# A change to a kernel

A Trainium2 kernel in raw Bass. Each change is traced through the code before it is run; then its result is given, and at the end why.

## The inputs

From the reference program:

~~~python
kernel_name = 'mk_xattn_ffn_d1_seqx_r8_9e6e47'
~~~

The reference program's inputs, by name, type and shape:

~~~text
x: float32 [16, 128, 256]
fside_S2_0: float32 [128]
ctx_2048: float32 [16, 128, 256]
L0_xattn_k: float32 [16, 256]
L0_ffn_Wg: float32 [16, 256]
L0_ffn_W1: float32 [16, 176, 256]
L0_ffn_W3: float32 [16, 176, 256]
L0_ffn_W2: float32 [16, 256, 176]
L0_ffn_Ws1: float32 [352, 256]
L0_ffn_Ws3: float32 [352, 256]
L0_ffn_Ws2: float32 [256, 352]
~~~

## The kernel

This version passes the check below. Parts that the changes do not touch are left out, as marked.

~~~python
from contextlib import ExitStack
import numpy as np
import concourse.bass as bass
from concourse import mybir
ALU = mybir.AluOpType
ACT = mybir.ActivationFunctionType
AX_X = mybir.AxisListType.X
F32 = mybir.dt.float32
BF16 = mybir.dt.bfloat16
I32 = mybir.dt.int32
U32 = mybir.dt.uint32
P = 128
B, D, L = 16, 128, 256
H, C = 16, 8
HH = H // 2
UNITS = B * D // P
LB = L // P
KV = HH * P
EPS = 1e-5
E, TOPK, G = 16, 4, 4
# ... lines 21 to 24 left out
NSH = 2
TOK = B * D
REGION = TOK + P
TILES = TOK * TOPK // P + E
ROW = L + 2 * E
SW = NSH * INTER
CHUNKS = tuple((c, min(P, SW - c)) for c in range(0, SW, P))
GT = 4
GROUPS = UNITS // GT
BATCHES = 2
TB = UNITS // BATCHES
ROUTE0 = TB + 2
# ... lines 37 to 49 stand in the diff
        def sem(name):
            return ctx.enter_context(nc.semaphore(name))
        bank = [ctx.enter_context(nc.psum_tensor(f"bank{i}", [P, 512], F32)) for i in range(8)]
        w13 = sb("w13", [P, E, LB, 2 * INTER])
        ws13 = sb("ws13", [P, LB, 2, SW])
        ws2 = sb("ws2", [P, len(CHUNKS), L])
        w2 = sb("w2", [HI, E, 2, L])
        wg = sb("wg", [P, LB, E])
        toep = sb("toep", [P, H, L])
        ctx_rep = sb("ctx_rep", [P, 2, HH, L])
        kv = sb("kv", [P, 2, LB, KV])
        prod = sb("prod", [P, 4, 2, L])
# ... lines 62 to 68 left out
        resid = sb("resid", [P, UNITS, L])
        rows = sb("rows", [P, UNITS, ROW])
        xn_tr_all = sb("xn_tr_all", [P, UNITS, LB, P])
        logits = sb("logits", [P, UNITS, E])
        st1 = sb("st1", [P, 2, 16])
        st2 = sb("st2", [P, 2, 16])
        ident = sb("ident", [P, P])
        sum_i = sb("sum_i", [P, 2, 32])
        blocks = sb("blocks", [P, P])
        skip_w = sb("skip_w", [P, 2, P])
        bias_c = sb("bias_c", [P, 2])
        neg_half = sb("neg_half", [P, 1])
        before = sb("before", [P, P], BF16)
        ones = sb("ones", [P, P], BF16)
        low = sb("low", [P, G, G])
        io_e = sb("io_e", [P, E])
        io_tok = sb("io_tok", [P, UNITS])
# ... lines 86 to 91 stand in the diff
        sel_bf = sb("sel_bf", [P, UNITS, E], BF16)
        slot_i = sb("slot_i", [P, UNITS, TOPK], I32)
# ... lines 94 to 99 stand in the diff
        late = w13[:, E - LATE:E, :, :].rearrange("p e b n -> p (e b n)")
        tmp = [late, ctx_rep[:].rearrange("p q h l -> p (q h l)")]
        wide_m = kv_flat[0:1, 2048:2048 + TILES * E].rearrange("p (t e) -> p t e", e=E)
        meta = kv_flat[0:1, 2048 + TILES * E:2048 + TILES * (E + 6)].rearrange("p (i t) -> p i t", i=6)
        tf = toep[:].rearrange("p h l -> p (h l)")
        cut = [0]
        def carve(n):
            cut[0] += n
            return tf[:, cut[0] - n:cut[0]]
        xg = [carve(ROW) for _ in range(DEPTH)]
        x_tr = [carve(L).rearrange("p (b n) -> p b n", b=LB) for _ in range(2)]
        act1 = [carve(INTER) for _ in range(2)]
        hid = [carve(INTER) for _ in range(2)]
        hid_tr = [carve(2 * P)[0:HI, :].rearrange("p (b n) -> p b n", b=2) for _ in range(2)]
        y_sb = [carve(L) for _ in range(DEPTH)]
        gate_c = [carve(2) for _ in range(DEPTH)]
        act_s = [kv_flat[:, 3 * GT * P:4 * GT * P], prod[:, 0, :, :].rearrange("p h l -> p (h l)")]
# ... lines 117 to 127 stand in the diff
        tr_ps = bank[6][:, 0:L].rearrange("p (b n) -> p b n", b=LB)
        xn_ps = bank[7][:, 0:L].rearrange("p (b n) -> p b n", b=LB)
        logit_ps = bank[7][:, 0:E]
        rank_ps = [bank[i][:, at:at + TB * E].rearrange("p (t e) -> p t e", e=E) for i, at in ((5, 256), (6, 0))]
        count_ps = bank[6][:, 256:256 + UNITS * E].rearrange("p (t e) -> p t e", e=E)
        up_ps = [bank[i][:, 0:2 * INTER] for i in (0, 1)]
        ht_ps = [bank[i][0:HI, 0:2 * P].rearrange("p (b n) -> p b n", b=2) for i in (2, 3)]
        dn_ps = [bank[i][:, 0:L] for i in (4, 5)]
        xt_ps = [bank[i][:, 0:L].rearrange("p (b n) -> p b n", b=LB) for i in (6, 7)]
        wait_taken = sem("wait_taken")
        k_in, k_zero, toep_in = sem("k_in"), sem("k_zero"), [sem(f"toep_in{n}") for n in range(4)]
        bias_in, wg_in, wsh_in, w_in = sem("bias_in"), sem("wg_in"), sem("wsh_in"), sem("w_in")
        x0_in, x_in = sem("x0_in"), [sem("x_in0"), sem("x_in1")]
        ctr_in, cn_in, cr_in = ([sem(f"{n}{q}") for q in range(2)] for n in ("ctx_tr_in", "ctx_n_in", "ctx_rep_in"))
        const = sem("const")
        skipw_ready, sums_ready = sem("skipw_ready"), sem("sums_ready")
        s1a, s1b, s1c, s1d = sem("bn1"), sem("mean1"), sem("vareps1"), sem("rstd1")
        v_ready, vc_ready, vt_ps, vt_ready = sem("v_ready"), sem("vc_ready"), sem("vt_ps"), sem("vt_ready")
        kv0_ready, kv1_ready = sem("kv0_ready"), sem("kv1_ready")
        conv_done, prod_ready, even_done, sum_done = sem("conv_done"), sem("prod_ready"), sem("even_done"), sem("sum_done")
        g_done, skip_ready, xa_ready, resid_ready = sem("g_done"), sem("skip_ready"), sem("xa_ready"), sem("resid_ready")
        s2a, s2b, s2c, s2d, s2e = sem("bn2"), sem("mean2"), sem("vareps2"), sem("rstd2"), sem("shift2")
        xn_ready, row_ready, xt_done, xnt_ready, xnt_all = (
            sem("xn_ready"), sem("row_ready"), sem("xt_done"), sem("xnt_ready"), sem("xnt_all"))
        logits_done, logits_ready = sem("logits_done"), sem("logits_ready")
        r = sem("route_step")
        counted, pad_ready = sem("counted"), sem("pad_ready")
        mx_sub, exp_done, sel_ready, rank_done, slots_ready, map_ready = (
            sem("mx_sub"), sem("exp_done"), sem("sel_ready"), sem("rank_done"), sem("slots_ready"), sem("map_ready"))
        scattered, padded = sem("scattered"), sem("padded")
        s_up, s_silu, s_hid, s_down = sem("shared_up"), sem("shared_silu"), sem("shared_hid"), sem("shared_down")
        rows_in = [sem(f"rows_in{b}") for b in range(DEPTH)]
        xtr_ps, xtr_ready, up_done, silu_done, hid_ready, ht_done, htr_ready, dn_done = (
            sem("xtr_ps"), sem("xtr_ready"), sem("up_done"), sem("silu_done"), sem("hid_ready"), sem("ht_done"),
# ... lines 162 to 171 stand in the diff
            return bass.AP(part.tensor, part.offset + P - 1, [list(part.ap[0]), [P, LB], [-1, P]])
        def at_least(eng, s, n):
            if isinstance(n, int) and n <= 0:
                return
            eng.wait_ge(s, n)
        def part(eng):
            eng.sem_inc(wait_taken, 1)
        def units(eng, step, between):
            for u in range(4):
                step(u, u % 2, u // 2 + 1 + u % 2, u == 0, False)
            with eng.Fori(2, ROUTE0 // 2) as it:
                step(it * 2, 0, it + 1, False, False)
                step(it * 2 + 1, 1, it + 2, False, False)
            for u in range(ROUTE0, UNITS):
                between(u)
                step(u, u % 2, u // 2 + 1 + u % 2, False, u == UNITS - 1)
            between(UNITS)
        def routed(eng, step):
            for t in range(2 * DEPTH):
                step(t, t % DEPTH, t // DEPTH)
            with eng.Fori(2, TILES // DEPTH - 1) as it:
                for b in range(DEPTH):
                    step(it * DEPTH + b, b, it)
            for b in range(DEPTH):
# ... lines 196 to 202 stand in the diff
                late = not (isinstance(u, int) and u < 2)
                if late:
                    sp.dma_start(resid[:, bass.ds(u, 1), :].rearrange("p a l -> p (a l)"),
                                 x_d[bass.ds(u, 1)].rearrange("a p l -> (a p) l")).then_inc(x_in[q], 16)
                    sp.wait_ge(kv0_ready, u - 1)
                    sp.wait_ge(kv1_ready, u - 1)
                if what in ("tr", None):
                    sp.dma_start(ctx_tr[:, q, :, :].rearrange("p b n -> p (b n)"),
                                 ctxt_d[bass.ds(u, 1)].rearrange("a p n -> (a p) n")).then_inc(ctr_in[q], 16)
                if late:
                    sp.wait_ge(skip_ready, u - 1)
                    sp.wait_ge(vc_ready, u - 1)
                if what in ("n", None):
                    sp.dma_start(ctx_n[:, q, :],
                                 ctx_d[bass.ds(u, 1)].rearrange("a p l -> (a p) l")).then_inc(cn_in[q], 16)
                if late:
                    sp.wait_ge(prod_ready, (u - 1) * 4)
                src = ctxr_d[bass.ds(u, 1)].rearrange("a g n -> (a g) n")
                src = src.unsqueeze(1).to_broadcast([2 * C, C, HH * L])
                if what in ("rep", None):
                    sp.dma_start(ctx_rep[:, q, :, :].rearrange("p h l -> p (h l)"), src).then_inc(cr_in[q], 16)
            def load_expert(e, landed):
                sp.dma_start(w13[:, bass.ds(e, 1), :, :].rearrange("p a b n -> p (a b n)"),
                             w13_d[:, bass.ds(e, 1), :, :].rearrange("p a b n -> p (a b n)")).then_inc(landed, 16)
                sp.dma_start(w2[:, bass.ds(e, 1), :, :].rearrange("p a b n -> p (a b n)"),
                             w2_d[:, bass.ds(e, 1), :, :].rearrange("p a b n -> p (a b n)")).then_inc(landed, 16)
            sp.dma_start(resid[:, 0:2, :], x_d[0:2].rearrange("u p l -> p u l")).then_inc(x0_in, 16)
# ... lines 230 to 235 left out
            def load_toep(q):
                for part in range(2):
                    h = q * HH + part * HH // 2
                    first = kpad_d[h:h + HH // 2, 0:L]
                    window = bass.AP(first.tensor, first.offset, [[1, P], [3 * P, HH // 2], [1, L]])
# ... lines 241 to 249 left out
            with sp.Fori(1, (E - LATE) // 2) as it:
                load(it * 2, 0)
                load_expert(it * 2, w_in)
                load(it * 2 + 1, 1)
                load_expert(it * 2 + 1, w_in)
# ... lines 255 to 257 left out
                    sp.dma_start(ws13[:], ws13_d).then_inc(wsh_in, 16)
                elif u == E - LATE + 1:
                    sp.dma_start(ws2[:, 0:2, :], ws2_d[0:2 * P].rearrange("(c p) l -> p c l", p=P)).then_inc(wsh_in, 16)
                    sp.dma_start(ws2[0:SW - 2 * P, 2, :], ws2_d[2 * P:]).then_inc(wsh_in, 16)
                else:
                    load_expert(u - (E - LATE + 2), w_in)
            sp.wait_ge(slots_ready, 1)
            with sp.Fori(E - LATE, E) as e:
                load_expert(e, w_in)
            sp.wait_ge(pad_ready, 1)
            with sp.Fori(0, E) as e:
# ... lines 269 to 274 stand in the diff
            def gather(t, b, before):
                if tail_tile(t):
                    at = sp.value_load(tile_row[0:1, t:t + 1], min_val=0, max_val=E * REGION)
                    sp.dma_start(rows[:, b, :], rows_d[bass.ds(at, P)]).then_inc(tail_in[b], 16)
                    return
                if not (isinstance(t, int) and t < DEPTH):
                    sp.wait_ge(xtr_ps, t - (DEPTH - 1))
# ... lines 282 to 311 stand in the diff
            def copy_v(u, q):
                act.wait_ge(vt_ps, u + 1)
                if not (isinstance(u, int) and u < 2):
                    act.wait_ge(kv0_ready, u - 1)
                    act.wait_ge(kv1_ready, u - 1)
                nc.scalar.activation(v_tr[:, q, :, :], tr_ps, ACT.Copy).then_inc(vt_ready, 1)
            def normal(u, q):
                act.wait_ge(s2e, u + 1)
                if not (isinstance(u, int) and u < 2):
                    act.wait_ge(xt_done, u - 1)
                part(act)
                nc.scalar.activation(xn[:, q, :], resid[:, bass.ds(u, 1), :].rearrange("p a l -> p (a l)"),
                                     ACT.Identity, bias=st2[:, q, 10:11], scale=st2[:, q, 9:10]).then_inc(xn_ready, 1)
                nc.scalar.activation(rows[:, bass.ds(u, 1), 0:L].rearrange("p a l -> p (a l)"),
                                     resid[:, bass.ds(u, 1), :].rearrange("p a l -> p (a l)"),
                                     ACT.Identity, bias=st2[:, q, 10:11], scale=st2[:, q, 9:10]).then_inc(row_ready, 1)
            def copy_xn(u, q):
                act.wait_ge(xt_done, u + 1)
                if not (isinstance(u, int) and u < 2):
                    act.wait_ge(logits_done, u - 1)
                nc.scalar.activation(xn_tr[:, q, :, :], xn_ps, ACT.Copy).then_inc(xnt_ready, 1)
                nc.scalar.activation(xn_tr_all[:, bass.ds(u, 1), :, :].rearrange("p a b n -> p (a b) n"), xn_ps,
                                     ACT.Copy).then_inc(xnt_all, 1)
            def copy_logits(u):
                act.wait_ge(logits_done, u + 1)
                part(act)
                nc.scalar.activation(logits[:, bass.ds(u, 1), :].rearrange("p a e -> p (a e)"), logit_ps,
                                     ACT.Copy).then_inc(logits_ready, 1)
            def step(u, q, landed, first, last):
                second = not (isinstance(u, int) and u < 2)
# ... lines 342 to 350 left out
            def exponentials(b):
                act.wait_ge(mx_sub, b + 1)
                nc.scalar.activation(tmp[b][:, TB * E:2 * TB * E], tmp[b][:, 0:TB * E], ACT.Exp).then_inc(exp_done, 1)
# ... lines 354 to 357 left out
            def src_tr(w, p):
                if not (isinstance(w, int) and w < 2):
# ... lines 360 to 362 left out
            def silu(w, p):
                act.wait_ge(up_done, w + 1)
                if not (isinstance(w, int) and w < 2):
                    act.wait_ge(hid_ready, w - 1)
                nc.scalar.activation(act1[p], up_ps[p][:, 0:INTER], ACT.Silu).then_inc(silu_done, 1)
            def store_y(t, p, b, before):
                act.wait_ge(dn_done, t + 1)
                at_least(act, y_sent[b], before * 16)
                nc.scalar.activation(y_sb[b], dn_ps[p], ACT.Copy).then_inc(y_ready, 1)
# ... lines 372 to 392 left out
            def routed_step(t, b, before):
                p = b % 2
                silu(t, p)
                if not (isinstance(t, int) and t == TILES - 1):
                    src_tr(t + 1, 1 - p)
                if not (isinstance(t, int) and t < 2):
                    store_y(t - 2, p, (b - 2) % DEPTH, before if b >= 2 else before - 1)
            routed(act, routed_step)
            store_y(TILES - 2, 0, DEPTH - 2, TILES // DEPTH - 1)
            store_y(TILES - 1, 1, DEPTH - 1, TILES // DEPTH - 1)
        @block.gpsimd
        def _(pool):
            n = [0]
            def done(ins):
                n[0] += 1
                ins.then_inc(const, 1)
                pool.wait_ge(const, n[0])
            nc.gpsimd.memset(zeros, 0.0).then_inc(k_zero, 1)
            done(nc.gpsimd.memset(neg_half[:], -0.5))
            done(nc.gpsimd.memset(ident[:], 0.0))
            done(nc.gpsimd.affine_select(out=ident[:], in_=ident[:], compare_op=ALU.not_equal, fill=1.0, base=0,
                                         pattern=[[-1, P]], channel_multiplier=1))
            done(nc.gpsimd.memset(sum_i[:], 0.0))
            done(nc.gpsimd.memset(blocks[:], 1.0))
            bv = blocks[:].rearrange("p (n j) -> p n j", j=C)
            done(nc.gpsimd.affine_select(out=bv, in_=bv, compare_op=ALU.is_ge, fill=0.0, base=0,
                                         pattern=[[-C, P // C], [0, C]], channel_multiplier=1))
            done(nc.gpsimd.affine_select(out=bv, in_=bv, compare_op=ALU.is_ge, fill=0.0, base=C - 1,
                                         pattern=[[C, P // C], [0, C]], channel_multiplier=-1))
# ... lines 422 to 424 left out
            def v_ctx(u, q, landed):
                pool.wait_ge(v_ready, u + 1)
                if not (isinstance(u, int) and u < 2):
                    pool.wait_ge(resid_ready, u - 1)
                pool.wait_ge(cn_in[q], landed * 16)
                nc.gpsimd.tensor_tensor(vc[:, q, :].rearrange("p (b n) -> p b n", b=LB), v_forward(q),
                                        ctx_n[:, q, :].rearrange("p (b n) -> p b n", b=LB), ALU.mult).then_inc(vc_ready, 1)
            def kv_block1(u, q, landed):
                pool.wait_ge(vt_ready, u + 1)
                if not (isinstance(u, int) and u < 2):
                    pool.wait_ge(conv_done, 4 * (u - 1))
                pool.wait_ge(ctr_in[q], landed * 16)
                nc.gpsimd.tensor_tensor(
                    kv[:, q, 1, :].rearrange("p (g i j) -> p g i j", i=C, j=C),
                    v_tr[:, q, 1, :].rearrange("p (g i) -> p g i", i=C).unsqueeze(3).to_broadcast([P, 2 * HH, C, C]),
                    ctx_tr[:, q, 1, :].rearrange("p (g j) -> p g j", j=C).unsqueeze(2).to_broadcast([P, 2 * HH, C, C]),
                    ALU.mult).then_inc(kv1_ready, 1)
            def x_work(u, q):
                pool.wait_ge(xa_ready, u + 1)
                pool.wait_ge(skip_ready, u + 1)
                rv = resid[:, bass.ds(u, 1), :].rearrange("p a l -> p (a l)")
                nc.gpsimd.tensor_tensor(rv, rv, skip[:, q, :], ALU.add).then_inc(resid_ready, 1)
# ... lines 447 to 460 left out
            def scatter(u):
                pool.wait_ge(slots_ready, u // TB + 1)
                pool.wait_ge(row_ready, u + 1)
                for k in range(TOPK):
                    pool.indirect_dma_start(
                        rows_d, bass.IndirectOffsetOnAxis(ap=slot_i[:, u, k:k + 1].bitcast(U32), axis=0),
                        rows[:, u, :], None).then_inc(scattered, 16)
            def routing_constants():
                done(nc.gpsimd.memset(ones[:], 1.0))
                done(nc.gpsimd.affine_select(out=before[:], in_=ones[:], compare_op=ALU.is_gt, fill=0.0, base=0,
                                             pattern=[[1, P]], channel_multiplier=-1))
                done(nc.gpsimd.memset(low[:], 1.0))
                done(nc.gpsimd.affine_select(out=low[:], in_=low[:], compare_op=ALU.is_gt, fill=0.0, base=0,
                                             pattern=[[1, G], [-1, G]], channel_multiplier=0))
                exact = dict(allow_small_or_imprecise_dtypes=True)
                done(nc.gpsimd.iota(io_e[:], [[1, E]], base=0, channel_multiplier=0, **exact))
                done(nc.gpsimd.iota(io_tok[:], [[P, UNITS]], base=0, channel_multiplier=1, **exact))
# ... lines 478 to 485 stand in the diff
                    routing_constants()
                if u >= SCATTER0:
                    scatter(u - SCATTER0)
            v_stats(0, 0)
            kv_block1(0, 0, 1)
            v_ctx(0, 0, 1)
            units(pool, step, between)
            x_work(UNITS - 1, 1)
# ... lines 494 to 516 stand in the diff
                return resid[:, bass.ds(u, 1), :].rearrange("p a l -> p (a l)")
            def stats1(u, q, landed):
                if isinstance(u, int) and u < 2:
                    dve.wait_ge(x0_in, 16)
                else:
                    dve.wait_ge(x_in[q], (landed - 1) * 16)
                    part(dve)
                nc.vector.bn_stats(st1[:, q, 0:6], tile(u)).then_inc(s1a, 1)
                dve.wait_ge(s1a, u + 1)
                part(dve)
                nc.vector.bn_aggr(st1[:, q, 6:8], st1[:, q, 0:6]).then_inc(s1b, 1)
                dve.wait_ge(s1b, u + 1)
                nc.vector.tensor_scalar(st1[:, q, 8:9], st1[:, q, 7:8], EPS, None, ALU.add).then_inc(s1c, 1)
            def norm1(u, q):
                dve.wait_ge(s1d, u + 1)
                if not (isinstance(u, int) and u < 2):
                    dve.wait_ge(vt_ps, u - 1)
                    dve.wait_ge(vc_ready, u - 1)
                nc.vector.tensor_scalar(v_forward(q), tile(u).rearrange("p (b n) -> p b n", b=LB), st1[:, q, 6:7], st1[:, q, 9:10],
                                        ALU.subtract, ALU.mult).then_inc(v_ready, 1)
            def kv_block0(u, q, landed):
                dve.wait_ge(ctr_in[q], landed * 16)
                dve.wait_ge(vt_ready, u + 1)
                if not (isinstance(u, int) and u < 2):
                    dve.wait_ge(conv_done, 4 * (u - 1))
                nc.vector.tensor_tensor(
                    kv[:, q, 0, :].rearrange("p (g i j) -> p g i j", i=C, j=C),
                    v_tr[:, q, 0, :].rearrange("p (g i) -> p g i", i=C).unsqueeze(3).to_broadcast([P, 2 * HH, C, C]),
                    ctx_tr[:, q, 0, :].rearrange("p (g j) -> p g j", j=C).unsqueeze(2).to_broadcast([P, 2 * HH, C, C]),
                    ALU.mult).then_inc(kv0_ready, 1)
            def product(u, q, g, landed, first):
# ... lines 548 to 553 left out
                nc.vector.tensor_tensor(prod[:, g, :, :], y_ps[g], ctx_rep[:, q, h0:h0 + 3:2, :],
                                        ALU.mult).then_inc(prod_ready, 1)
            def add_x(u, q):
                dve.wait_ge(sum_done, u + 1)
                nc.vector.tensor_tensor(tile(u), o_ps, tile(u), ALU.add).then_inc(xa_ready, 1)
            def skip_term(u, q):
                dve.wait_ge(g_done, u + 1)
                if not (isinstance(u, int) and u < 2):
                    dve.wait_ge(resid_ready, u - 1)
                nc.vector.tensor_tensor(skip[:, q, :], g_ps, ctx_n[:, q, :], ALU.mult).then_inc(skip_ready, 1)
            def stats2(u, q):
# ... lines 565 to 568 left out
                if not (isinstance(u, int) and u < 2):
# ... lines 570 to 573 left out
                nc.vector.tensor_scalar(st2[:, q, 8:9], st2[:, q, 7:8], EPS, None, ALU.add).then_inc(s2c, 1)
            def shift2(u, q):
                dve.wait_ge(s2d, u + 1)
                nc.vector.scalar_tensor_tensor(st2[:, q, 10:11], st2[:, q, 6:7], -1.0, st2[:, q, 9:10],
                                               ALU.mult, ALU.mult).then_inc(s2e, 1)
            def step(u, q, landed, first, last):
# ... lines 580 to 583 left out
                if isinstance(u, int) and u >= ROUTE0:
# ... lines 585 to 588 left out
                if first:
                    dve.wait_ge(bias_in, 16)
                    dve.wait_ge(const, C_BLOCKS)
                    for i in range(2):
                        nc.vector.tensor_scalar(skip_w[:, i, :], blocks[:], bias_c[:, i:i + 1], None, ALU.mult
                                                ).then_inc(skipw_ready, 1)
                if isinstance(u, int) and u == ROUTE0 + 3:
# ... lines 596 to 603 left out
                if isinstance(u, int) and u >= ROUTE0:
# ... lines 605 to 610 left out
            dve.wait_ge(const, C_SUM)
            for par in range(2):
                nc.vector.tensor_reduce(sum_i[:, par, 16 * par:16 * par + 16].rearrange("p (b j) -> p b j", j=C),
                                        ident[:].rearrange("p (b i j) -> p b j i", b=2, i=C), AX_X, ALU.add
# ... lines 615 to 617 left out
            def then(ins):
                n[0] += 1
                ins.then_inc(r, 1)
                dve.wait_ge(r, n[0])
            NE = TB * E
            def flat(b, i):
                return tmp[b][:, i * NE:(i + 1) * NE]
            def te(b, i):
                return flat(b, i).rearrange("p (t e) -> p t e", e=E)
# ... lines 627 to 630 left out
            def onehot(b):
                return tmp[b][:, 12 * NE:16 * NE].rearrange("p (t k e) -> p t k e", t=TB, k=TOPK)
            def wide(b):
                return tmp[b][:, 16 * NE:20 * NE]
            def tiles_of(b):
                return slice(b * TB, (b + 1) * TB)
            def less_max(b):
                lg = logits[:, tiles_of(b), :]
                mx = small(b, 0, TB)
                dve.wait_ge(logits_ready, (b + 1) * TB)
                then(nc.vector.tensor_reduce(mx, lg, AX_X, ALU.max))
                nc.vector.tensor_tensor(te(b, 0), lg, mx.unsqueeze(2).to_broadcast([P, TB, E]),
                                        ALU.subtract).then_inc(mx_sub, 1)
            def scores(b):
                total, part_of = small(b, TB, TB), small(b, 2 * TB, TB)
                dve.wait_ge(exp_done, b + 1)
                then(nc.vector.tensor_reduce(total, te(b, 1), AX_X, ALU.add))
                then(nc.vector.reciprocal(part_of, total))
                then(nc.vector.tensor_tensor(te(b, 3), te(b, 1), part_of.unsqueeze(2).to_broadcast([P, TB, E]),
                                             ALU.mult))
            def groups(b):
                best = small(b, 32, TB * G)
                then(nc.vector.tensor_reduce(best, flat(b, 3).rearrange("p (n i) -> p n i", i=GE), AX_X, ALU.max))
                gm = best.rearrange("p (t g) -> p t g", g=G)
                other = gm.unsqueeze(2).to_broadcast([P, TB, G, G])
                own = gm.unsqueeze(3).to_broadcast([P, TB, G, G])
                then(nc.vector.tensor_tensor(tgg(b, 4), other, own, ALU.is_equal))
                then(nc.vector.tensor_tensor(tgg(b, 5), other, own, ALU.is_gt))
                dve.wait_ge(const, C_ALL)
                then(nc.vector.tensor_tensor(tgg(b, 4), tgg(b, 4), low[:].unsqueeze(1).to_broadcast([P, TB, G, G]),
                                             ALU.mult))
                then(nc.vector.tensor_tensor(tgg(b, 5), tgg(b, 4), tgg(b, 5), ALU.add))
            def keep_groups(b):
                rank, top = small(b, 64, TB * G), small(b, 96, TB * G)
                then(nc.vector.tensor_reduce(rank, flat(b, 5).rearrange("p (n o) -> p n o", o=G), AX_X, ALU.add))
                then(nc.vector.tensor_scalar(top, rank, TOP_G - 0.5, None, ALU.is_lt))
                kept = top.unsqueeze(2).to_broadcast([P, TB * G, GE])
                ng = lambda i: flat(b, i).rearrange("p (n i) -> p n i", i=GE)
                then(nc.vector.tensor_tensor(ng(4), ng(3), kept, ALU.mult))
                then(nc.vector.scalar_tensor_tensor(ng(5), kept, -1.0, ng(4), ALU.add, ALU.add))
            def choose(b):
                for t in range(TB):
                    last = nc.vector.max(top8[:, b * TB + t, :], te(b, 5)[:, t, :])
                then(last)
                for t in range(TB):
                    last = nc.vector.max_index(top_i[:, b * TB + t, :], top8[:, b * TB + t, :], te(b, 5)[:, t, :])
                then(last)
            def choices(b):
                idx_f = small(b, 128, TB * TOPK).rearrange("p (t k) -> p t k", k=TOPK)
                then(nc.vector.tensor_copy(idx_f, top_i[:, tiles_of(b), 0:TOPK]))
                then(nc.vector.tensor_tensor(onehot(b), idx_f.unsqueeze(3).to_broadcast([P, TB, TOPK, E]),
                                             io_e[:].unsqueeze(1).unsqueeze(1).to_broadcast([P, TB, TOPK, E]),
                                             ALU.is_equal))
            def marks(b):
                then(nc.vector.tensor_tensor(te(b, 4), onehot(b)[:, :, 0, :], onehot(b)[:, :, 1, :], ALU.add))
                then(nc.vector.tensor_tensor(te(b, 6), onehot(b)[:, :, 2, :], onehot(b)[:, :, 3, :], ALU.add))
                then(nc.vector.tensor_tensor(te(b, 7), te(b, 4), te(b, 6), ALU.add))
                nc.vector.tensor_copy(sel_bf[:, tiles_of(b), :], te(b, 7)).then_inc(sel_ready, 1)
# ... lines 689 to 700 stand in the diff
                                             io_reg[:].unsqueeze(1).to_broadcast([P, TB, E]), ALU.add))
            def slots(b):
                wv = wide(b).rearrange("p (t k e) -> p t k e", k=TOPK, e=E)
                then(nc.vector.tensor_tensor(wv, onehot(b), te(b, 2).unsqueeze(2).to_broadcast([P, TB, TOPK, E]),
                                             ALU.mult))
                slot_f = small(b, 160, TB * TOPK)
                then(nc.vector.tensor_reduce(slot_f, wide(b).rearrange("p (n e) -> p n e", e=E), AX_X, ALU.add))
                nc.vector.tensor_copy(slot_i[:, tiles_of(b), :].rearrange("p t k -> p (t k)"), slot_f
                                      ).then_inc(slots_ready, 1)
            cnt, tiles_e = meta[:, 0, 0:E], meta[:, 0, E:2 * E]
            upto = [meta[:, 1, 0:E], meta[:, 1, E:2 * E]]
            def rows_per_expert():
                dve.wait_ge(counted, 1)
                then(nc.vector.tensor_reduce(cnt, count_ps[0:1].rearrange("p t e -> p e t"), AX_X, ALU.add))
                nc.vector.tensor_tensor(pad_at[:], cnt, io_reg[0:1, :], ALU.add).then_inc(pad_ready, 1)
            def tiles_per_expert():
                jj = wide_m[:, 0:E, :]
                then(nc.vector.tensor_tensor(jj, cnt.unsqueeze(2).to_broadcast([1, E, E]),
                                             io_j[:].unsqueeze(1).to_broadcast([1, E, E]), ALU.is_gt))
                then(nc.vector.tensor_reduce(tiles_e, jj, AX_X, ALU.add))
                then(nc.vector.tensor_copy(upto[0], tiles_e))
            def running_tiles():
                for i, sh in enumerate((1, 2, 4, 8)):
                    a, b = upto[i % 2], upto[1 - i % 2]
                    then(nc.vector.tensor_copy(b[:, 0:sh], a[:, 0:sh]))
                    then(nc.vector.tensor_tensor(b[:, sh:], a[:, sh:], a[:, 0:E - sh], ALU.add))
            def tile_owner():
                then(nc.vector.tensor_tensor(wide_m, io_t[:].unsqueeze(2).to_broadcast([1, TILES, E]),
                                             upto[0].unsqueeze(1).to_broadcast([1, TILES, E]), ALU.is_ge))
            def count_owner():
                then(nc.vector.tensor_reduce(meta[:, 2, :], wide_m, AX_X, ALU.add))
            def tiles_before():
                then(nc.vector.tensor_tensor(wide_m, wide_m, tiles_e.unsqueeze(1).to_broadcast([1, TILES, E]),
                                             ALU.mult))
            def count_before():
# ... lines 736 to 741 stand in the diff
                then(nc.vector.tensor_scalar(tile_row[:, 0:TILES], meta[:, 3, :], float(E * REGION), None, ALU.min))
            def last_send():
                holds = meta[:, 5, :]
                then(nc.vector.tensor_tensor(holds, io_t[:], upto[0][:, E - 1:E].to_broadcast([1, TILES]), ALU.is_lt))
                then(nc.vector.tensor_reduce(meta[:, 4, 0:DEPTH], holds.rearrange("p (j b) -> p b j", b=DEPTH),
                                             AX_X, ALU.add))
                then(nc.vector.tensor_scalar(tile_row[:, TILES:], meta[:, 4, 0:DEPTH], 16.0, None, ALU.mult))
            def tile_experts():
                then(nc.vector.tensor_scalar(meta[:, 5, :], meta[:, 2, :], E - 0.5, None, ALU.is_gt))
                then(nc.vector.scalar_tensor_tensor(meta[:, 3, :], meta[:, 4, :], float(-E), meta[:, 5, :],
                                                    ALU.add, ALU.mult))
                nc.vector.tensor_tensor(tile_e[:], meta[:, 3, :], meta[:, 2, :], ALU.add).then_inc(map_ready, 1)
# ... lines 754 to 772 left out
            def hidden(t, p, b):
                dve.wait_ge(silu_done, t + 1)
                if not (isinstance(t, int) and t < 2):
                    dve.wait_ge(ht_done, t - 1)
                dve.wait_ge(gate_ready, t + 1)
                nc.vector.scalar_tensor_tensor(hid[p], act1[p], gate_c[b][:, 0:1], up_ps[p][:, INTER:],
                                               ALU.mult, ALU.mult).then_inc(hid_ready, 1)
            def copy_h(w, p):
                dve.wait_ge(ht_done, w + 1)
                if not (isinstance(w, int) and w < 2):
                    dve.wait_ge(dn_done, w - 1)
                nc.vector.tensor_copy(hid_tr[p], ht_ps[p]).then_inc(htr_ready, 1)
            def hidden_shared(s):
# ... lines 786 to 790 left out
                nc.vector.tensor_tensor(hid_s[g % 2][0:rows_c, c, :], act_s[s % 2][0:rows_c, :],
                                        bank[2 * (s % 2) + 1][0:rows_c, :], ALU.mult).then_inc(s_hid, 1)
            def add_z(u):
                dve.wait_ge(s_down, u + 1)
                nc.vector.tensor_tensor(resid[:, u, :], dn_ps[u % 2], resid[:, u, :], ALU.add).then_inc(z_added, 1)
            def take(t, b, before):
# ... lines 797 to 802 left out
                if not (isinstance(t, int) and t < DEPTH):
                    dve.wait_ge(hid_ready, t + (1 - DEPTH))
                    dve.wait_ge(y_sent[b], before * 16)
                e = dve.value_load(tile_e[0:1, bass.ds(t, 1)], min_val=0, max_val=E - 1)
                nc.vector.tensor_copy(gate_c[b][:, 0:1], src[:, bass.ds(e + L, 1)]).then_inc(gate_ready, 1)
                nc.vector.tensor_copy(dest_i[b][:, 0:1], src[:, bass.ds(e + (L + E), 1)]).then_inc(dest_ready, 1)
# ... lines 809 to 853 left out
            last_send()
            tile_experts()
            hidden_shared(11)
            add_z(12)
            add_z(13)
            add_z(14)
            add_z(15)
            def routed_step(t, b, before):
                take(t, b, before)
                if not (isinstance(t, int) and t == 0):
                    copy_h(t - 1, 1 - b % 2)
# ... lines 865 to 881 stand in the diff
                pe.wait_ge(v_ready, u + 1)
                if not (isinstance(u, int) and u < 1):
                    pe.wait_ge(vt_ready, u)
                for blk in range(LB):
                    last = nc.tensor.transpose(tr_ps[:, blk, :], v[:, q, blk * P:(blk + 1) * P], ident[:])
                last.then_inc(vt_ps, 1)
            def convolve(u, q, g):
                pe.wait_ge(toep_in[2 * q + g % 2], 16)
                if g == 0:
                    pe.wait_ge(kv0_ready, u + 1)
                    pe.wait_ge(kv1_ready, u + 1)
                if not (isinstance(u, int) and u < 1):
# ... lines 894 to 901 left out
            def sums(u, par):
                pe.wait_ge(sums_ready, 2)
                pe.wait_ge(prod_ready, u * 4 + 2 + 2 * par)
                if par == 0 and not (isinstance(u, int) and u < 1):
# ... lines 906 to 910 left out
            def skip_sum(u, q):
                pe.wait_ge(skipw_ready, 2)
                pe.wait_ge(vc_ready, u + 1)
                if not (isinstance(u, int) and u < 1):
                    pe.wait_ge(skip_ready, u)
                nc.tensor.matmul(g_ps, skip_w[:, q, :], vc[:, q, :], start=True, stop=True).then_inc(g_done, 1)
            def transpose_xn(u, q):
                pe.wait_ge(xn_ready, u + 1)
                if not (isinstance(u, int) and u < 1):
# ... lines 920 to 931 left out
            def ranks(b):
                lo, hi = b * TB, (b + 1) * TB
# ... lines 934 to 939 left out
                for t in range(hi - 1):
                    to = max(t + 1, lo)
                    last = nc.tensor.matmul(rank_ps[b][:, to - lo:, :], ones[:],
                                            sel_bf[:, t:t + 1, :].to_broadcast([P, hi - to, E]),
                                            start=False, stop=t == hi - 2)
                last.then_inc(rank_done, 1)
            def step(u, q, landed, first, last):
                second = not (isinstance(u, int) and u < 2)
# ... lines 948 to 951 left out
                if isinstance(u, int) and u == ROUTE0 + 3:
# ... lines 953 to 963 left out
            pe.wait_ge(const, C_IDENT)
# ... lines 965 to 967 left out
            def up(t, p, b):
                pe.reg_load(expert_of[b], tile_e[0:1, bass.ds(t, 1)])
                e = pe.snap(expert_of[b], min_val=0, max_val=E - 1)
                if not (isinstance(t, int) and t < 2):
                    pe.wait_ge(hid_ready, t - 1)
                pe.wait_ge(xtr_ready, t + 1)
                for blk in range(LB):
                    last = nc.tensor.matmul(up_ps[p], x_tr[p][:, blk, :],
                                            w13[:, bass.ds(e, 1), blk, :].rearrange("p a n -> p (a n)"),
                                            start=blk == 0, stop=blk == LB - 1)
                last.then_inc(up_done, 1)
            def turn_h(w, p):
                pe.wait_ge(hid_ready, w + 1)
                if not (isinstance(w, int) and w < 2):
# ... lines 982 to 985 left out
            def turn_x(t, p, b, before):
# ... lines 987 to 992 left out
                if not (isinstance(t, int) and t < 2):
# ... lines 994 to 997 left out
            def up_shared(s):
# ... lines 999 to 1003 left out
                for w in range(2):
                    for blk in range(LB):
                        last = nc.tensor.matmul(
                            bank[2 * (s % 2) + w][0:rows_c, :].rearrange("p (u n) -> p u n", u=GT),
                            ws13[:, blk, w, c0:c0 + rows_c], xn_tr_all[:, GT * g:GT * (g + 1), blk, :],
                            start=blk == 0, stop=blk == LB - 1)
                last.then_inc(s_up, 1)
            def down_shared(u):
                g, i = divmod(u, GT)
                pe.wait_ge(s_hid, len(CHUNKS) * (g + 1))
                if u >= 2:
                    pe.wait_ge(z_added, u - 1)
# ... lines 1016 to 1019 left out
            def down(t, p, b):
                e = pe.snap(expert_of[b], min_val=0, max_val=E - 1)
                if not (isinstance(t, int) and t < 2):
                    pe.wait_ge(y_ready, t - 1)
                pe.wait_ge(htr_ready, t + 1)
                for c in range(2):
                    last = nc.tensor.matmul(dn_ps[p], hid_tr[p][:, c, :],
                                            w2[:, bass.ds(e, 1), c, :].rearrange("p a n -> p (a n)"),
# ... lines 1028 to 1056 left out
            pe.wait_ge(map_ready, 1)
# ... lines 1058 to 1061 left out
            pe.wait_ge(z_added, UNITS)
            def routed_step(t, b, before):
                p = b % 2
                up(t, p, b)
                if not (isinstance(t, int) and t == 0):
                    turn_h(t - 1, 1 - p)
                if not (isinstance(t, int) and t == TILES - 1):
                    turn_x(t + 1, 1 - p, (b + 1) % DEPTH, before + 1 if b == DEPTH - 1 else before)
                if not (isinstance(t, int) and t < 2):
                    down(t - 2, p, (b - 2) % DEPTH)
            routed(pe, routed_step)
            turn_h(TILES - 1, 1)
            down(TILES - 2, 0, DEPTH - 2)
            down(TILES - 1, 1, DEPTH - 1)
def kernel(x, fside_S2_0, ctx_2048, L0_xattn_k, L0_ffn_Wg, L0_ffn_W1, L0_ffn_W3, L0_ffn_W2, L0_ffn_Ws1, L0_ffn_Ws3,
# ... lines 1077 to 1101 left out
    ins = [nc.dram_tensor(n, a.shape, mybir.dt.from_np(a.dtype), kind="ExternalInput").ap() for n, a in arrays.items()]
    out = nc.dram_tensor("out", (UNITS, P, L), F32, kind="ExternalOutput").ap()
# ... lines 1104 to 1107 left out
~~~

## The check

Each version is built for the chip and then run in the instruction-level simulator with its race detector on. The run must end, and the outputs must be finite and agree with the reference within bounds. A version can fail by a data race, a semaphore race, a deadlock, NaN or inf, wrong values, a read of memory that it has not written, or a refusal by the build. The simulator fills memory that was never written with NaN and refuses most reads of bytes that still belong to an earlier tile. The race detector takes semaphore waits and drains, with what follows from them, as order. Queue order serves between TensorE's matmuls and transposes, except in the row-tile case below; on another engine it does not order a compute instruction's write after an earlier compute instruction's read, whatever the distance. It also counts as data races, when nothing orders them, two engines on one PSUM bank and 32-partition quadrant, reads included; two matmuls from different row tiles of one tiling mode into one bank and quadrant; and two Pool instructions in which different Q7 cores both read or both write the same 16 partitions, the cores being counted from each operand's start partition. A wait on an engine's compute instruction covers its earlier compute instructions. Most reads of SBUF or PSUM bytes last written under another tensor's name are refused, padding included.

## Change 1, to the kernel above

~~~diff
--- before.py
+++ after.py
@@ -37,13 +37,13 @@
 KEEP_WARM = 16
 SCATTER0 = ROUTE0 + 5
 LATE = 4
-FIN = 8
 DEPTH = 4
+OUT_CUTS = 4
 HEADS = (0, 4, 1, 5)
 def build(nc, x_d, ctx_d, ctxt_d, ctxr_d, k_d, bias_d, wg_d, w13_d, w2_d, ws13_d, ws2_d, out_d):
     kpad_d = nc.dram_tensor("kpad_scratch", (H, 3 * P), F32, kind="Internal").ap()
     rows_d = nc.dram_tensor("rows_scratch", ((E + 1) * REGION, ROW), F32, kind="Internal").ap()
-    y_d = nc.dram_tensor("y_scratch", (TOPK * TOK + 2 * E * P, L), F32, kind="Internal").ap()
+    y_d = nc.dram_tensor("y_scratch", (TOK + 2 * E * P, L), F32, kind="Internal").ap()
     with ExitStack() as ctx:
         def sb(name, shape, dt=F32):
             return ctx.enter_context(nc.sbuf_tensor(name, shape, dt))
@@ -86,6 +86,7 @@
         io_reg = sb("io_reg", [P, E])
         io_j = sb("io_j", [1, E])
         io_t = sb("io_t", [1, TILES])
+        io_sent = sb("io_sent", [1, TILES + DEPTH])
         pad_row = sb("pad_row", [P, 2, ROW])
         top8 = sb("top8", [P, UNITS, 8])
         top_i = sb("top_i", [P, UNITS, 8], U32)
@@ -94,6 +95,7 @@
         tile_e = sb("tile_e", [1, TILES], I32)
         tile_row = sb("tile_row", [1, TILES + DEPTH], I32)
         pad_at = sb("pad_at", [1, E], I32)
+        send_after = sb("send_after", [1, TILES], I32)
         skip = vc
         zeros = prod[0:H, :, :, :].rearrange("p g h l -> p (g h l)")[:, 0:P - 1]
         kv_flat = kv[:].rearrange("p q b n -> p (q b n)")
@@ -117,11 +119,6 @@
         hid_s = [mem.rearrange("p (c n) -> p c n", c=len(CHUNKS))
                  for mem in (tmp[1][:, 2560:2560 + 3 * GT * P], kv_flat[:, 0:3 * GT * P])]
         dest_i = [sb(f"dest_i{i}", [P, 1], I32) for i in range(DEPTH)]
-        fin = [mem[:, TOPK * L * i:TOPK * L * (i + 1)].rearrange("p (k l) -> p k l", k=TOPK)
-               for mem in (ctx_rep[:].rearrange("p q h l -> p (q h l)"),
-                           xn_tr_all[:].rearrange("p u b n -> p (u b n)")) for i in range(FIN // 2)]
-        fin_a, fin_b, fin_o = ([kv_flat[:, (3 * i + n) * L:(3 * i + n + 1) * L] for i in range(DEPTH)]
-                               for n in range(3))
         y_ps = [bank[i][:, :].rearrange("p (h l) -> p h l", h=2) for i in range(4)]
         o_ps = bank[4][:, 0:L]
         g_ps = bank[5][:, 0:L]
@@ -162,10 +159,9 @@
             sem("htr_ready"), sem("dn_done"))
         gate_ready, dest_ready, z_added, y_ready = sem("gate_ready"), sem("dest_ready"), sem("z_added"), sem("y_ready")
         tail_in = [sem(f"tail_in{b}") for b in range(DEPTH)]
+        sum_open = sem("sum_open")
         y_sent = [sem(f"y_sent{b}") for b in range(DEPTH)]
-        fin_in = [sem(f"fin_in{b}") for b in range(FIN)]
-        fa, fb, fc, fo = sem("fin_a"), sem("fin_b"), sem("fin_c"), sem("fin_o")
-        out_sent = [sem(f"out_sent{b}") for b in range(DEPTH)]
+        out_sent = sem("out_sent")
         block = ctx.enter_context(nc.Block())
         def v_forward(q):
             part = v[:, q, :]
@@ -196,7 +192,7 @@
                 step(TILES - DEPTH + b, b, TILES // DEPTH - 1)
         def tail_tile(t):
             return isinstance(t, int) and t > TILES - DEPTH
-        C_IDENT, C_SUM, C_BLOCKS, C_ALL = 3, 4, 7, 18
+        C_IDENT, C_SUM, C_BLOCKS, C_ALL = 3, 4, 7, 19
         @block.sync
         def _(sp):
             def load(u, q, what=None):
@@ -269,6 +265,11 @@
                 at = sp.value_load(pad_at[0:1, bass.ds(e, 1)], min_val=0, max_val=E * REGION)
                 sp.dma_start(rows_d[bass.ds(at, P)], pad_row[:, 0, :]).then_inc(padded, 16)
             sp.dma_start(rows_d[E * REGION:E * REGION + P], pad_row[:, 1, :]).then_inc(padded, 16)
+            def open_sum(u):
+                sp.wait_ge(z_added, u + 1)
+                sp.dma_start(y_d[u * P:(u + 1) * P], resid[:, u, :]).then_inc(sum_open, 16)
+            for u in range(UNITS - DEPTH):
+                open_sum(u)
             sp.wait_ge(map_ready, 1)
             sp.wait_ge(padded, 16 * (E + 1))
             sp.wait_ge(scattered, 16 * UNITS * TOPK)
@@ -282,30 +283,19 @@
                     sp.wait_ge(dest_ready, t - (DEPTH - 1))
                 at = sp.value_load(tile_row[0:1, bass.ds(t, 1)], min_val=0, max_val=E * REGION)
                 sp.dma_start(xg[b], rows_d[bass.ds(at, P)]).then_inc(rows_in[b], 16)
+                if isinstance(t, int) and t < DEPTH:
+                    open_sum(UNITS - DEPTH + t)
             routed(sp, gather)
             sends = [sp.value_load(tile_row[0:1, TILES + b:TILES + b + 1], min_val=16 * (TOPK * UNITS // DEPTH),
                                    max_val=16 * (TILES // DEPTH)) for b in range(DEPTH)]
             for b in range(DEPTH):
                 sp.wait_ge(y_sent[b], sends[b])
-            y_v = y_d[0:TOPK * TOK].rearrange("(k n) l -> n k l", k=TOPK)
-            def final(u):
-                if u >= FIN:
-                    sp.wait_ge(fa, u - FIN + 1)
-                    sp.wait_ge(fb, u - FIN + 1)
-                sp.dma_start(fin[u % FIN], y_v[u * P:(u + 1) * P]).then_inc(fin_in[u % FIN], 16)
-            def store(u):
-                sp.wait_ge(fo, u + 1)
-                sp.dma_start(out_d[u], fin_o[u % DEPTH]).then_inc(out_sent[u % DEPTH], 16)
-            for u in range(FIN):
-                sp.wait_ge(y_ready, TILES - 8 + u)
-                final(u)
-            for u in range(FIN, UNITS):
-                final(u)
-                store(u - FIN)
-            for u in range(UNITS - FIN, UNITS):
-                store(u)
+            sum_v = y_d[0:TOK].rearrange("(c p r) l -> c p (r l)", c=OUT_CUTS, p=P)
+            out_v = out_d.rearrange("u n l -> (u n) l").rearrange("(c p r) l -> c p (r l)", c=OUT_CUTS, p=P)
+            for c in range(OUT_CUTS):
+                sp.dma_start(out_v[c], sum_v[c]).then_inc(out_sent, 16)
+            sp.wait_ge(out_sent, 16 * OUT_CUTS)
             for b in range(DEPTH):
-                sp.wait_ge(out_sent[b], 16 * (UNITS // DEPTH))
                 sp.wait_ge(y_sent[b], 16 * (TILES // DEPTH))
         @block.scalar
         def _(act):
@@ -478,8 +468,10 @@
                 done(nc.gpsimd.iota(io_reg[:], [[REGION, E]], base=0, channel_multiplier=0, **exact))
                 done(nc.gpsimd.iota(io_j[:], [[P, E]], base=0, channel_multiplier=0, **exact))
                 done(nc.gpsimd.iota(io_t[:], [[1, TILES]], base=0, channel_multiplier=0, **exact))
+                done(nc.gpsimd.iota(io_sent[:], [[16, TILES // DEPTH + 1], [0, DEPTH]], base=-16,
+                                    channel_multiplier=0, **exact))
                 done(nc.gpsimd.memset(pad_row[:, :, 0:L + E], 0.0))
-                done(nc.gpsimd.iota(pad_row[:, :, L + E:], [[E * P, 2], [P, E]], base=TOPK * TOK, channel_multiplier=1,
+                done(nc.gpsimd.iota(pad_row[:, :, L + E:], [[E * P, 2], [P, E]], base=TOK, channel_multiplier=1,
                                     **exact))
             def between(u):
                 if u == ROUTE0:
@@ -494,23 +486,25 @@
             x_stats(UNITS - 1, 1)
             for u in range(UNITS + 1 - SCATTER0, UNITS):
                 scatter(u)
-            def send(t, b):
+            def send(t, b, it):
                 pool.wait_ge(y_ready, t + 1)
                 pool.wait_ge(dest_ready, t + 1)
+                if not (isinstance(t, int) and t < 2):
+                    pool.wait_ge(y_sent[(b - 2) % DEPTH], it * 16 + 16 if b >= 2 else it * 16)
+                if not (isinstance(t, int) and t < 1):
+                    sent = pool.value_load(send_after[0:1, bass.ds(t, 1)], min_val=1, max_val=16 * (TILES // DEPTH))
+                    pool.wait_ge(y_sent[(b - 1) % DEPTH], sent)
                 part(pool)
                 pool.indirect_dma_start(
                     y_d, bass.IndirectOffsetOnAxis(ap=dest_i[b][:, 0:1].bitcast(U32), axis=0),
-                    y_sb[b], None).then_inc(y_sent[b], 16)
-            with pool.Fori(0, TILES // DEPTH) as it:
+                    y_sb[b], None, compute_op=ALU.add).then_inc(y_sent[b], 16)
+            pool.wait_ge(map_ready, 1)
+            pool.wait_ge(sum_open, 16 * UNITS)
+            for b in range(DEPTH):
+                send(b, b, 0)
+            with pool.Fori(1, TILES // DEPTH) as it:
                 for b in range(DEPTH):
-                    send(it * DEPTH + b, b)
-            pool.wait_ge(z_added, UNITS)
-            for u in range(UNITS):
-                pool.wait_ge(fin_in[u % FIN], 16 * (u // FIN + 1))
-                if u >= DEPTH:
-                    pool.wait_ge(fo, u - DEPTH + 1)
-                nc.gpsimd.tensor_tensor(fin_b[u % DEPTH], fin[u % FIN][:, 3, :], resid[:, u, :],
-                                        ALU.add).then_inc(fb, 1)
+                    send(it * DEPTH + b, b, it)
         @block.vector
         def _(dve):
             def tile(u):
@@ -689,12 +683,7 @@
             def places(b):
                 out = rows[:, tiles_of(b), :]
                 then(nc.vector.tensor_tensor(out[:, :, L:L + E], te(b, 7), te(b, 3), ALU.mult))
-                then(nc.vector.scalar_tensor_tensor(te(b, 8), onehot(b)[:, :, 2, :], 2.0, onehot(b)[:, :, 1, :],
-                                                    ALU.mult, ALU.add))
-                then(nc.vector.scalar_tensor_tensor(te(b, 9), onehot(b)[:, :, 3, :], 3.0, te(b, 8), ALU.mult, ALU.add))
-                then(nc.vector.scalar_tensor_tensor(out[:, :, L + E:], te(b, 9), float(TOK),
-                                                    io_tok[:, tiles_of(b)].unsqueeze(2).to_broadcast([P, TB, E]),
-                                                    ALU.mult, ALU.add))
+                then(nc.vector.tensor_copy(out[:, :, L + E:], io_tok[:, tiles_of(b)].unsqueeze(2).to_broadcast([P, TB, E])))
             def slot_of_expert(b):
                 dve.wait_ge(rank_done, b + 1)
                 then(nc.vector.tensor_tensor(te(b, 2), rank_ps[b],
@@ -736,6 +725,10 @@
                 then(nc.vector.tensor_reduce(meta[:, 3, :], wide_m, AX_X, ALU.add))
             def first_rows():
                 then(nc.vector.tensor_tensor(meta[:, 4, :], io_t[:], meta[:, 3, :], ALU.subtract))
+                then(nc.vector.tensor_scalar(meta[:, 5, :], meta[:, 4, :], 0.5, 16.0, ALU.is_lt, ALU.mult))
+                then(nc.vector.tensor_tensor(meta[:, 5, :], meta[:, 5, :], io_sent[:, DEPTH - 1:DEPTH - 1 + TILES],
+                                             ALU.add))
+                then(nc.vector.tensor_scalar(send_after[:], meta[:, 5, :], 1.0, None, ALU.max))
                 then(nc.vector.tensor_scalar(meta[:, 5, :], meta[:, 2, :], float(REGION), None, ALU.mult))
                 then(nc.vector.scalar_tensor_tensor(meta[:, 3, :], meta[:, 4, :], float(P), meta[:, 5, :],
                                                     ALU.mult, ALU.add))
@@ -865,17 +858,6 @@
                 hidden(t, b % 2, b)
             routed(dve, routed_step)
             copy_h(TILES - 1, 1)
-            for u in range(UNITS):
-                b = u % DEPTH
-                dve.wait_ge(fin_in[u % FIN], 16 * (u // FIN + 1))
-                nc.vector.tensor_tensor(fin_a[b], fin[u % FIN][:, 0, :], fin[u % FIN][:, 1, :], ALU.add).then_inc(fc, 1)
-                dve.wait_ge(fc, u + 1)
-                nc.vector.tensor_tensor(fin_a[b], fin_a[b], fin[u % FIN][:, 2, :], ALU.add).then_inc(fa, 1)
-                dve.wait_ge(fa, u + 1)
-                dve.wait_ge(fb, u + 1)
-                if u >= DEPTH:
-                    dve.wait_ge(out_sent[b], 16 * (u // DEPTH))
-                nc.vector.tensor_tensor(fin_o[b], fin_a[b], fin_b[b], ALU.add).then_inc(fo, 1)
         @block.tensor
         def _(pe):
             def transpose_v(u, q):
~~~

### Trace

1. Hunks in order.
 - Constants: `FIN` goes, `OUT_CUTS = 4` comes. `y_d` shrinks to TOK + 2·E·P = 2048 + 4096 = 6144 rows.
 - New SBUF tensors `io_sent` [1, 84] F32 and `send_after` [1, 80] I32. The `fin*` aliases go.
 - Semaphores: `sum_open` is added, `out_sent` becomes single, `fin_in` and `fa`/`fb`/`fc`/`fo` go. `C_ALL` goes from 18 to 19.
 - SP: `open_sum` copies `resid` into `y_d`, twelve before the gathers and four among them. The final phase becomes four DRAM-to-DRAM copies.
 - Pool: one new iota, a new pad base, `send` accumulates with new waits, and the final adds go.
 - DVE: `places` writes the token number, `first_rows` writes `send_after`, and the final loop goes.

2. Space. The additions are 336 + 320 = 656 bytes per partition. Lines 21 to 24 and 62 to 68 (`INTER` and several tensors) are left out, so the total cannot be formed. This stays a small residual risk.

3. Does `C_ALL` match? `routing_constants` gains exactly one `done(...)`, the `io_sent` iota, so 18 + 1 = 19. `C_IDENT`, `C_SUM` and `C_BLOCKS` lie before it. DVE waits `const` at `C_ALL` in `groups`, ahead of `places` and `first_rows`, so `io_tok` and `io_sent` are written before they are read. The pattern [[16, 21], [0, 4]] has 84 elements, the size of `io_sent`. It is given on a flat view, while the `pad_row` iota has a matching 3-D view. Whether the builder wants equal ranks is not shown.

4. Values of `send_after`. `io_sent[i]` = 16·(i//4) − 16, and the slice starts at 3, so tile t gets 16·((t+3)//4) − 16 = 16·((t−1)//4). For t=1 that is 0, t=4 gives 0, t=5 gives 16, t=41 gives 160, t=79 gives 304. Tile t−1 is number (t−1)//4 in its slot, so this base value means every earlier send of that slot. If `meta[:, 4, :]` is below 0.5, 16 is added, which requires t−1 itself. The maximum is 304 + 16 = 320 = 16·(80//4), equal to `max_val`. The floor of 1 touches t = 1 to 4 only: Pool then waits for the first increment of t−1, whose send Pool has already issued. Can another increment meet that wait? For t=4, slot 3 has only send 3 so far, so no. The partial wait proves no landing, and step 6 asks whether any is needed.

5. Waits on t−2. For b=2, it=0 the wait is `y_sent[0]` ≥ 16, which is tile 0. For b=0, it=10 (t=40) it is `y_sent[2]` ≥ 160; tile 38 is send number 9 of slot 2, so ten sends make 160. For t=79 it is `y_sent[1]` ≥ 320, which is tile 77. The index (b−2)%4 and the bound agree for all four b. Each send therefore follows full completion of t−2, and through earlier sends of all before it. At most t−1 is in flight, and no slot has two sends in flight. The Trainium skill's DMA page warns that increments of two DMAs sharing a semaphore can mix, and that does not arise here.

6. Can t−1 and t accumulate into one row? The same page says an accumulate reads its destination and writes it later, and loses a write that lands between. It also wants indices unique within one DMA.
 - Within a real tile, all rows belong to one expert, and a token picks an expert once, so the destinations are unique.
 - If t is not the first tile of its expert, t−1 holds other tokens of that expert, so the rows are disjoint.
 - If t is the first, `meta4` = 0 and t−1 is awaited in full.
 - Padding of expert e has destination TOK + e·P + p. Only that expert's last tile holds it, and p differs per row.

7. What of unused tiles? There `meta2` = 16 and `meta5` = 1, so `tile_e` = (`meta4` − 16) + 16 = `meta4` = t − total. `last_send` overwrites `meta[:, 4, 0:DEPTH]`, but tiles 0 to 3 are always used (total ≥ 64), so their factor is 0. At most 16 tiles are unused, so their columns run 0 to 15, all different. The destinations are 2048 + 2048 + 128·column + p, at most 6143, inside `y_d`. Two adjacent unused tiles hit different rows, so the relaxed wait is safe for them too.

8. Who writes each row before it is accumulated into? Rows 0 to 2047 come from `open_sum`, and Pool waits `sum_open` ≥ 16·16 = 256, the full count of all sixteen copies. Rows 2048 to 6143 have no writer in the printed lines before the accumulate. An accumulate onto them reads unwritten DRAM scratch and leaves NaN under the simulator's fill. The final copies take `y_d[0:TOK]` only, and each padding row is touched once, so no NaN reaches the output. Whether the simulator counts the destination operand of an accumulating DMA as a refused read, or stops on that sum, is not settled by the code. This is the main open risk.

9. Deadlock through the later gathers? SP waits `z_added` ≥ 12 before gather 0, then 13, 14, 15, 16 after gathers 0 to 3. DVE issues `add_z(12)` to `add_z(15)` before `routed_step`, and PE has its own `z_added` ≥ 16 wait before its routed loop. An early `turn_x(0)` would need gather 0, available after twelve `add_z`. Gather 1 needs only the thirteenth. PE lines 1058 to 1061 are left out; the printed lines show no cycle. Pool waits for 256 on `sum_open`, which SP reaches after gather 3. Gathers 4 to 76 wait for `xtr_ps` and `dest_ready`; no gather waits for a send directly. ACT's `y_sb` and DVE's `take` wait for sends four tiles back, and those sends need only earlier ones.

10. Is `send_after` ready for Pool's `value_load`? Its write is wrapped in `then`, and DVE later raises `map_ready`, which Pool awaits before the loop. DVE computes `meta5` in steps, each with its own wait, and `meta5` is rewritten only after `send_after` has been written. A register bound in `wait_ge` is already used for `sends[b]`. Operands are SBUF, with F32 converted to I32.

11. `places`: `tensor_copy` writes io_tok = u·128 + p over [P, TB, E]. `open_sum(u)` puts `resid[:, u, :]` at row u·128 + p, the same number. The residual plus shared term therefore receives the four gated outputs, the same sum as before up to fp32 order. Accumulation is issued from Pool, which the skill's DMA page requires.

12. Ending. SP waits `y_sent[b]` ≥ `sends[b]`, the count of used tiles in slot b; sends of a slot do not overlap, so these have landed. Unused sends may still run, but only on rows ≥ 4096, clear of `y_d[0:TOK]`. The cuts are 4·128·4 = 2048 rows on both sides, in the same order. SP then waits 64 on `out_sent` and 320 on each `y_sent`. The removed Pool wait on `z_added` is carried by `sum_open`, because each copy follows its `z_added`. `resid` has no later writer.

13. Weighing. The riskiest new access is the pair of overlapping read-modify-writes on `y_d`. It is closed by `pool.wait_ge(y_sent[(b - 1) % DEPTH], sent)` together with the distinct `tile_e` of unused tiles. Open are the unwritten padding rows (G or E, if the simulator tracks an accumulate's destination), the flat iota view and space. None is certain, and the counts and destinations fit exactly. The forecast is a pass.

Verdict before the run: it passes the check (chance of passing: 66 in 100).

### Result

The version failed with a semaphore race.

~~~text
SemaphoreRace: Pool (I-1565) waits for semaphore $189 y_sent0 >= 1, which can be met part-way through Pool (I-1552) (incremented it to 16): on hardware the wait may pass before all of it has landed.
~~~

## Trying a fix

Step 4 computed the partial wait but took it as harmless. In `send`, tile 1 waits on `y_sent[0]` for `send_after[1]`. Its base is 16·((1−1)//4) = 0, and `first_rows` raises that to 1 through `ALU.max` unless tile 1 opens an expert. Hence `y_sent0 >= 1` in Pool's I-1565, while the send of tile 0, I-1552, raises the semaphore to 16 in parts. The floor line sets the race off; tiles 2 to 4 can read the same 1, on slots 1, 2 and 3. A repair can leave only whole multiples of 16, which no wait here can meet part-way through a send's increment. A floor of 16 does so and names the previous send's full count, already issued by Pool; a wait for 0 would rest on a register-held zero being accepted. The `min_val` bound follows the floor.

~~~diff
--- before.py
+++ after.py
@@ -493,5 +493,5 @@
                     pool.wait_ge(y_sent[(b - 2) % DEPTH], it * 16 + 16 if b >= 2 else it * 16)
                 if not (isinstance(t, int) and t < 1):
-                    sent = pool.value_load(send_after[0:1, bass.ds(t, 1)], min_val=1, max_val=16 * (TILES // DEPTH))
+                    sent = pool.value_load(send_after[0:1, bass.ds(t, 1)], min_val=16, max_val=16 * (TILES // DEPTH))
                     pool.wait_ge(y_sent[(b - 1) % DEPTH], sent)
                 part(pool)
@@ -729,5 +729,5 @@
                 then(nc.vector.tensor_tensor(meta[:, 5, :], meta[:, 5, :], io_sent[:, DEPTH - 1:DEPTH - 1 + TILES],
                                              ALU.add))
-                then(nc.vector.tensor_scalar(send_after[:], meta[:, 5, :], 1.0, None, ALU.max))
+                then(nc.vector.tensor_scalar(send_after[:], meta[:, 5, :], 16.0, None, ALU.max))
                 then(nc.vector.tensor_scalar(meta[:, 5, :], meta[:, 2, :], float(REGION), None, ALU.mult))
                 then(nc.vector.scalar_tensor_tensor(meta[:, 3, :], meta[:, 4, :], float(P), meta[:, 5, :],
~~~

Tiles 1 to 4 now await the previous send in full, which Pool has already issued, so no deadlock arises. From tile 5 the values stay 16 to 320; the one uncounted send, t−1, is ordered after t−5 through the waits two tiles back. No space or semaphore is added. The remaining risk is the accumulate onto padding rows of `y_d` that no printed line writes, which the first fault may have hidden; their NaN does not reach the output. Chance of passing: 80 in 100.

The patched version passed the check.

The run confirms that the semaphore race is gone; the patched version was not run on a chip. The patch orders more than the data needs: within one expert, sends 1 to 4 now await the previous send in full, which gives up that overlap. From tile 5 the thresholds are as before. The check accepted the accumulate onto the padding rows, which no printed line writes beforehand; left-out lines could. The `min_val` hunk was not tested alone.

## Why change 1 failed

The rule is in the message: a wait that can be met part-way through a DMA's increments is a race. The Trainium skill's DMA page likewise says that only the full 16 means landed. Before the change Pool's sends were plain writes to separate rows of `y_d`, and Pool's `send` itself had no wait on `y_sent`.

On a chip the early pass looks harmless (not run). Where the value is 1, tiles t−1 and t belong to one expert and hit different rows, and an expert's first tile loads at least 16. The failing wait protected nothing, so only the checker objects; the repair makes it a complete wait, at the price of overlap among the first sends.

The trace in hindsight. Step 4 went wrong. It derived the threshold and wrote "The partial wait proves no landing", then passed the matter to step 6, which asked only whether the rows collide. The assumption was that a wait which no data depends on cannot fail, although the check lists semaphore races apart from data races. `.then_inc(y_sent[b], 16)` beside a floor of 1.0 showed the mismatch before the run.

Step 4's test, "Can another increment meet that wait?", was too narrow: the parts of one DMA's own increment meet it. Step 5 took from the DMA page only the warning about two DMAs on one semaphore. Step 13's "the counts and destinations fit exactly" is therefore false for the counts.

The padding rows of step 8 and the flat iota view of step 3 stand unchanged in the patched version, so neither fails this check. That settles nothing about a chip.

To carry over. Compare each value that a DMA wait's threshold can take, computed ones included, with the counts that whole DMA increments reach: where the wait can be met part-way through an increment, it is a semaphore race for this checker, even where no data depends on the wait.
